# A change to a kernel

A Trainium2 kernel in raw Bass. Each change is traced through the code before it is run; then its result is given, and at the end why.

## The inputs

From the reference program:

~~~python
kernel_name = 'mk_conv_preact_d1_conv_nchw256_r2_ec796a'
_drawn_inputs = setup_inputs
def setup_inputs(seed: int=0):
    np.random.seed(seed)
    _w = jnp.asarray
    def _rec_inputs():
        import jax
        import jax.numpy as jnp
        _gk = jax.random.key(seed)
        x = -0.0002928 + 1 * jax.random.normal(jax.random.fold_in(_gk, 1), (4, 128, 32, 32), jnp.float32)
        return x
    x = _rec_inputs()
    def _L0_conv_setup():
        import jax, jax.numpy as jnp
        import numpy as np
        THRESHOLD = 10.0
        K = 24
        EPS = 1e-09
        BN_EPS = 1e-05
        key = jax.random.key(seed)
        k0, k1, k2, k3 = jax.random.split(key, 4)
        B, C, H, W = (4, 128, 32, 32)
        x = jax.random.normal(k0, (B, C, H, W), jnp.float32)
        fc_w = jax.random.normal(k1, (C, C), jnp.float32) * (1.0 / np.sqrt(C))
        fc_b = jax.random.normal(k2, (C,), jnp.float32) * 0.01
        dist_w = jax.random.normal(k3, (32, C), jnp.float32) * (1.0 / np.sqrt(C))
        bn_gamma = jnp.ones((C,), jnp.float32)
        bn_beta = jnp.zeros((C,), jnp.float32)
        return {'x': x, 'fc_w': fc_w, 'fc_b': fc_b, 'dist_w': dist_w, 'bn_gamma': bn_gamma, 'bn_beta': bn_beta}
    _L0_conv_all = _L0_conv_setup()
    _L0_conv_in = {k: v for k, v in _L0_conv_all.items() if k in ('fc_w', 'fc_b', 'dist_w', 'bn_gamma', 'bn_beta')}
    del _L0_conv_all
    return {'x': x, 'L0_conv_fc_w': _L0_conv_in['fc_w'], 'L0_conv_fc_b': _L0_conv_in['fc_b'], 'L0_conv_dist_w': _L0_conv_in['dist_w'], 'L0_conv_bn_gamma': _L0_conv_in['bn_gamma'], 'L0_conv_bn_beta': _L0_conv_in['bn_beta']}
def setup_inputs(seed=0):
    import zlib
    import numpy as np
    out = dict(_drawn_inputs(seed))
    spreads = {'L0_conv_bn_gamma': (1.0, 0.2), 'L0_conv_bn_beta': (0.0, 0.1)}
    factors = {}
    for name, (base, spread) in spreads.items():
        noise = np.random.default_rng([zlib.crc32(name.encode()), seed]).standard_normal(out[name].shape)
        drawn = base * np.exp(spread * noise) if base else spread * noise
        out[name] = jnp.asarray(drawn.astype(out[name].dtype))
    for name, factor in factors.items():
        out[name] = (out[name] * factor).astype(out[name].dtype)
    return out
~~~

## The kernel

This version passes the check below. Parts that the changes do not touch are left out, as marked.

~~~python
from contextlib import ExitStack
import concourse.bass as bass
from concourse import mybir
from concourse.alu_op_type import AluOpType as ALU
import numpy as np
ACT = mybir.ActivationFunctionType
AX = mybir.AxisListType
F32 = mybir.dt.float32
BF16 = mybir.dt.bfloat16
I32 = mybir.dt.int32
P = 128
B, C, N, E = 4, 128, 1024, 32
TILES = N // P
ALL = B * TILES
HALF = N // 2
TH = TILES // 2
PIECES = 3
NEAREST = 24
CHUNK = 64
CHUNKS = N // CHUNK
GROUP = 4
GN_EPS, BN_EPS, DEG_EPS = 1e-5, 1e-5, 1e-9
assert GN_EPS == BN_EPS
KEYS = 8
HS = TILES
SIGNS = 3
THRS = 4
LAG = 2
AHEAD = 5
X_STEP, EMB_STEP, EMB_FIRST = 3, 6, 1
T_BLOCKS = HALF // (C + 1)
T_BANKS = -(-TILES // T_BLOCKS)
ROWS = E + 2
SECOND = P // 2
LAST_IN = -float(np.nextafter(np.float32(100), np.float32(200))) / 2
FIRST_OUT = -float(np.nextafter(np.float32(-2 * LAST_IN), np.float32(200))) / 2
FULL = N - 2 * NEAREST
UNDER = P * FULL - 0.5
UNDER_BITS = int(np.float32(UNDER).view(np.int32))
KEY_SCALE = float(np.nextafter(np.float32(1), np.float32(0)))
SELF_NOISE = 2.0 ** -11
SELF_MOST = 49.0
LOWEST = -3.0e38
HIGHEST = -1.0e-20
C_GROUP, C_IDENT, C_SQ, C_LR = 0, P, 2 * P, 3 * P
C_ONE = C_LR + 4
C_END = C_ONE + 1
# ... lines 48 to 52 left out
    for row in (0, SECOND):
# ... lines 54 to 59 left out
def halves():
    return [(h, slice(h * HALF, (h + 1) * HALF)) for h in range(2)]
def build(nc, x, fc_wT, fc_b, dist_wide, gamma, beta, const, norm_rows, inv_rows, out):
    ctx = ExitStack()
    with ctx:
        def sb(name, shape, dt=F32):
            return ctx.enter_context(nc.sbuf_tensor(name, shape, dt))
        def ps(name, shape, dt=F32):
            return ctx.enter_context(nc.psum_tensor(name, shape, dt))
        def sem(name):
            return ctx.enter_context(nc.semaphore(name))
# ... lines 71 to 73 left out
        cst = sb("cst", [P, C_END])
# ... lines 75 to 91 left out
        right = sb("right", [P, 2, N])
        nsq = sb("nsq", [P, B, TILES])
        vast = sb("vast", [P, TILES])
        noise = sb("noise", [P, B, TILES])
        x32 = sb("x32", [P, N])
        xr32 = sb("xr32", [P, N])
        xp = sb("xp", [P, 2, TILES, PIECES * C + 1], BF16)
        key = sb("key", [P, KEYS, N])
        cand = sb("cand", [P, 2, CHUNKS, 8])
        cwork = sb("cwork", [P, 2, CHUNKS * 8])
        top = sb("top", [P, 3, 8])
        thr = sb("thr", [P, THRS])
        low = sb("low", [P, THRS])
        least = sb("least", [P, THRS])
        work = sb("work", [P, N])
        sign = sb("sign", [P, SIGNS, N], BF16)
        H = sb("H", [P, HS, N], BF16)
        HT = sb("HT", [P, 2, TILES, N], BF16)
        cs = sb("cs", [P, B, TILES])
        picked = sb("picked", [P, 1])
        rdv = sb("rdv", [P, B, TILES])
# ... lines 113 to 116 left out
        dvb = sb("dvb", [P, 2, N])
# ... lines 118 to 122 left out
        pg = ps("pg", [P, 2, HALF])
        pt = ps("pt", [P, T_BANKS, HALF])
        po = ps("po", [P, 2, HALF])
        misc = ps("misc", [P, HALF])
        names = ("const_in d_in w_in x_in0 x_in1 x_in23 out_done setup ones_cols gstat gmean gdm gvar gsd gscale "
                 "xn0_ready xn_ready filled drained e_sq n_filled l_made r_made norm_out norm_in x_hi x_res x_mid "
                 "x_lo limited signed lowered flagged flag_read clipped key_used h_ready h_used t_scaled t_hi t_res "
                 "t_mid t_lo rdv_ready rdv_out dvb_in spread dvb_made o_ready o_used y_ready step slow_step stats_done bn_sd "
                 "bn_affine silu_done summed filler_set").split()
        s = {n: sem("s_" + n) for n in names}
        ht_in = [sem(f"s_ht_in{t}") for t in range(TILES)]
        def x_cols(b, t, q, wide=C):
            at = q * C + (q > 0)
            return xp[:, b % 2, t, at:at + wide]
        T_GROUPS = [[(0, 3), (3, 1)], [(4, 2), (6, 2)]]
        g_sums = [misc, misc, po[:, 0, :]]
        block = ctx.enter_context(nc.Block())
        first_pairs = [("emb", 0, 0), ("key", 0, 0), ("key", 0, 1), ("x", 0, 0), ("key", 0, 2), ("key", 0, 3),
                       ("key", 0, 4)]
        def pairs_of_step(b, t):
            got = []
            k = b * TILES + t + AHEAD
            if k < ALL:
                got.append(("key", k // TILES, k % TILES))
            if t == X_STEP and b + 1 < B:
                got.append(("x", b + 1, 0))
            if b == 0 and t == EMB_FIRST:
                got.append(("emb", 1, 0))
            if t == EMB_STEP and b + 2 < B:
                got.append(("emb", b + 2, 0))
            return got
        pair = {f: p for p, f in enumerate(first_pairs + [f for b in range(B) for t in range(TILES)
                                                           for f in pairs_of_step(b, t)])}
        GATHER = {}
        for b in range(1, B):
            for t in range(3, TILES):
                GATHER[b, t] = (b - 1, 10 if b == B - 1 and t > 3 else 8)
            if b + 1 < B:
                GATHER[b + 1, 0] = (b - 1, 8)
        def parts(b):
            return [(0, HALF), (HALF, 3 * HALF // 2), (3 * HALF // 2, N)] if b == B - 1 else [(0, HALF), (HALF, N)]
        def out_bank(b, i):
            a, z = parts(b)[i]
            return ([pg[:, 0, :], pg[:, 1, :], misc] if b == B - 1 else [po[:, 0, :], po[:, 1, :]])[i][:, 0:z - a]
        SILUS = [(b, a, z) for b in range(B) for a, z in ([(0, HALF), (HALF, N)] if b == 0 else
                                                          parts(b) if b == B - 1 else [(0, N)])]
        SUMS = [(b, a, z) for b in range(B) for a, z in parts(b)]
        def silus_before(b, z):
            return 1 + [sb == b and sa < z <= sz for sb, sa, sz in SILUS].index(True)
        @block.sync
        def _(sp):
            sp.dma_start(x_sb[:, 0, 0:HALF], x[0, :, 0:HALF]).then_inc(s["x_in0"], 16)
            sp.dma_start(cst[:, :], const).then_inc(s["const_in"], 16)
            sp.wait_ge(s["x_in0"], 32)
            sp.dma_start(x_sb[:, 1, :], x[1]).then_inc(s["x_in1"], 16)
            sp.dma_start(x_sb[:, 2:B, :], x[2:B].rearrange("b c n -> c b n")).then_inc(s["x_in23"], 16)
            def norms_out(b):
                sp.wait_ge(s["r_made"], 2 * (b + 1))
                sp.dma_start(norm_rows[b:b + 1, :], right[E:E + 1, b % 2, :]).then_inc(s["norm_out"], 16)
            def norms_in(b):
                sp.wait_ge(s["norm_out"], 16 * (b + 1))
                sp.dma_start(nsq[:, b, :], norm_rows[b, :].rearrange("(t p) -> p t", p=P),
                             allow_slow_non_contiguous=True).then_inc(s["norm_in"], 16)
            def inverse_out(b):
                sp.wait_ge(s["rdv_ready"], b + 1)
                sp.dma_start(inv_rows[b, :].rearrange("(t p) -> p t", p=P), rdv[:, b, :],
                             allow_slow_non_contiguous=True).then_inc(s["rdv_out"], 16)
            def inverse_in(b):
                if b > 1:
                    sp.wait_ge(s["o_used"], 2 * (b - 1))
                sp.wait_ge(s["rdv_out"], 16 * (b + 1))
                sp.dma_start(dvb[:, b % 2, :], inv_rows[b:b + 1, :].to_broadcast([P, N])).then_inc(s["dvb_in"], 16)
            def transpose(b, t):
                k = b * TILES + t
                if t == 0 and b > 1:
                    sp.wait_ge(s["o_ready"], 2 * (b - 1))
                sp.wait_ge(s["h_ready"], k + 1)
                sp.dma_start_transpose(HT[:, b % 2, :, t * P:(t + 1) * P], H[:, k % HS, :])\
                    .then_inc(ht_in[t], 16)
# ... lines 202 to 204 left out
            norms_in(1)
            for b in range(B):
                for t in range(TILES):
                    transpose(b, t)
                    if b > 0 and t == 0:
                        inverse_in(b - 1)
                    if t == EMB_STEP - 1 and b + 2 < B:
                        norms_out(b + 2)
                    if t == EMB_STEP and b + 2 < B:
                        norms_in(b + 2)
                    if t == TILES - 1 and b < B - 1:
                        inverse_out(b)
            for i, (b, a, z) in enumerate(SUMS):
                sp.wait_ge(s["summed"], i + 1)
                sp.dma_start(out[b, :, a:z], y[:, b, a:z]).then_inc(s["out_done"], 16)
            sp.wait_ge(s["out_done"], 16 * len(SUMS))
        @block.tensor
        def _(pe):
# ... lines 223 to 225 left out
            def group_means(k, a, z):
                pe.wait_ge(s["gstat"], k + 1)
                pe.matmul(g_sums[k][:, 0:z - a], group, gn_mv[:, a:z, 0], start=True, stop=True).then_inc(s["gmean"], 1)
            def group_variances(k, a, z):
                pe.wait_ge(s["gdm"], k + 1)
                pe.matmul(g_sums[k][:, B:B + z - a], group, gn_q[:, a:z], start=True, stop=True).then_inc(s["gvar"], 1)
            def bank_free(p, h):
                if p > 0:
                    pe.wait_ge(s["drained"], 2 * (p - 1) + h + 1)
            def embed(b):
                p = pair["emb", b, 0]
                if b == 0:
                    pe.wait_ge(s["d_in"], 16)
                else:
                    pe.wait_ge(s["xn_ready"], b)
                for h, cols in halves():
                    if b == 0:
                        pe.wait_ge(s["xn0_ready"], h + 1)
                    bank_free(p, h)
                    pe.matmul(pg[:, h, :], dW[:, :], xn[:, b, cols], start=True, stop=False,
                              skip_group_check=True).then_inc(s["filled"], 1)
            def norms(b):
                for h, cols in halves():
                    rows = slice(h * SECOND, h * SECOND + E)
                    pe.wait_ge(s["e_sq"], 2 * b + h + 1)
                    pe.matmul(pg[:, h, :], sqsum[rows, :], esq[rows, cols], start=False, stop=True,
                              skip_group_check=True).then_inc(s["n_filled"], 1)
            def fill_x(b):
                p = pair["x", b, 0]
                if b == 0:
                    pe.wait_ge(s["w_in"], 16 * 4)
                for h, _ in halves():
                    bank_free(p, h)
                    for i in range(TH):
                        n = h * HALF + i * P
                        mm = pe.matmul(pg[:, h, i * C:(i + 1) * C], xn[:, b, n:n + P], wT[:, :], start=True, stop=True,
                                       skip_group_check=True)
                    mm.then_inc(s["filled"], 1)
            def fill_key(b, t):
                p = pair["key", b, t]
                for h, cols in halves():
                    if t == 0:
                        pe.wait_ge(s["r_made"], 2 * b + h + 1)
                        pe.wait_ge(s["l_made"], 2 * b + 1)
                    if t == TH and h == 0:
                        pe.wait_ge(s["l_made"], 2 * b + 2)
                    bank_free(p, h)
                    rows = slice(h * SECOND, h * SECOND + ROWS)
                    pe.matmul(pg[:, h, :], left[rows, b % 2, t * P:(t + 1) * P], right[rows, b % 2, cols],
                              start=True, stop=True).then_inc(s["filled"], 1)
            def flag(k):
                pe.wait_ge(s["lowered"], k + 1)
                if k > 0:
                    pe.wait_ge(s["flag_read"], k)
                pe.matmul(misc[0:1, 0:1], low[:, k % THRS:k % THRS + 1], cst[:, C_ONE:C_ONE + 1], start=True,
                          stop=True).then_inc(s["flagged"], 1)
            def scatter(k):
                b, t = divmod(k, TILES)
                if t == 0:
                    pe.wait_ge(s["x_lo"], 2 * (b + 1))
                    if b == 0:
                        pe.wait_ge(s["ones_cols"], 1)
                    if b > 0:
                        pe.wait_ge(s["t_scaled"], 2 * b)
                pe.wait_ge(s["h_ready"], k + 1)
                for j in range(TILES):
                    lhs = H[:, k % HS, j * P:(j + 1) * P]
                    at = j % T_BLOCKS * (C + 1)
                    for q in range(PIECES):
                        wide = C + 1 if q == 0 else C
                        mm = pe.matmul(pt[:, j // T_BLOCKS, at:at + wide], lhs, x_cols(b, t, q, wide),
                                       start=(t == 0 and j % T_BLOCKS == 0 and q == 0),
                                       stop=(t == TILES - 1 and q == PIECES - 1), skip_group_check=True)
                mm.then_inc(s["h_used"], 1)
            gathered = [0] * B
            def gather(b, n):
                for i in range(gathered[b], gathered[b] + n):
                    part, q, j = i // (PIECES * TILES), i // TILES % PIECES, i % TILES
                    a, z = parts(b)[part]
                    if i == 0:
                        for t in range(TILES):
                            pe.wait_ge(ht_in[t], 16 * (b + 1))
                        if b == B - 1:
                            pe.wait_ge(s["drained"], 2 * len(pair))
                            pe.wait_ge(s["flag_read"], ALL)
                    if q == 0 and j == 0 and 0 < b < B - 1:
                        pe.wait_ge(s["o_used"], 2 * (b - 1) + part + 1)
                    if part == 0 and j % TH == 0:
                        pe.wait_ge(s[("t_hi", "t_mid", "t_lo")[q]], 2 * b + j // TH + 1)
                    mm = pe.matmul(out_bank(b, part), tp[:, b % 2, q, j * C:(j + 1) * C],
                                   HT[:, b % 2, j, a:z], start=(j == 0 and q == 0),
                                   stop=(j == TILES - 1 and q == PIECES - 1), skip_group_check=True)
                    if q == PIECES - 1 and j == TILES - 1:
                        mm.then_inc(s["o_ready"], 1)
                gathered[b] += n
            def spread_inverse(b):
                pe.wait_ge(s["rdv_ready"], b + 1)
                for h in range(2):
                    pe.wait_ge(s["o_used"], 2 * (b - 1) + h + 1)
                    for i in range(TH):
                        t = h * TH + i
                        mm = pe.matmul(po[:, h, i * P:(i + 1) * P], rdv[:, b, t:t + 1].to_broadcast([P, P]), ident,
                                       start=True, stop=True, skip_group_check=True)
                    mm.then_inc(s["spread"], 1)
            def keep_busy(n):
                for i in range(n):
                    pe.matmul(po[:, i % 2, :], filler[:, 0:P], filler[:, :], start=True, stop=True,
                              skip_group_check=True)
            pe.wait_ge(s["filler_set"], 1)
            keep_busy(12)
# ... lines 336 to 346 left out
            fill_key(0, 1)
            keep_busy(2)
            fill_x(0)
            fill_key(0, 2)
            keep_busy(3)
            fill_key(0, 3)
            keep_busy(3)
            fill_key(0, 4)
            keep_busy(3)
            for b in range(B):
                for t in range(TILES):
                    k = b * TILES + t
                    for kind, bb, tt in pairs_of_step(b, t):
                        if kind == "key":
                            fill_key(bb, tt)
                        if kind == "x":
                            fill_x(bb)
                        if kind == "emb":
                            embed(bb)
                    if k == EMB_FIRST:
                        norms(1)
                    if k <= LAG:
                        keep_busy(3)
                    if k > LAG:
                        scatter(k - LAG - 1)
                    if (b, t) in GATHER:
                        gather(*GATHER[b, t])
                    if t == EMB_STEP and b + 2 < B:
                        norms(b + 2)
                    if k > 0:
                        flag(k - 1)
                    if k == 2:
                        group_means(2, 2, B)
                    if k == 3:
                        group_variances(2, 2, B)
            scatter(ALL - 3)
            flag(ALL - 1)
            scatter(ALL - 2)
            scatter(ALL - 1)
            spread_inverse(B - 1)
            gather(B - 1, len(parts(B - 1)) * PIECES * TILES)
        @block.scalar
        def _(act):
# ... lines 390 to 397 left out
            def group_sd(k, a, z):
                act.wait_ge(s["gvar"], k + 1)
                act.activation(gn_sd[:, a:z], g_sums[k][:, B:B + z - a], ACT.Sqrt, bias=eps_col[:, :]).then_inc(s["gsd"], 1)
            def squares(b):
                p = pair["emb", b, 0]
                for h, cols in halves():
                    act.wait_ge(s["filled"], 2 * p + h + 1)
                    act.activation(esq[:, cols], pg[:, h, :], ACT.Square).then_inc(s["e_sq"], 1)
            def operands(b):
                for h, cols in halves():
                    act.wait_ge(s["n_filled"], 2 * b + h + 1)
                    if b > 1:
                        act.wait_ge(s["norm_out"], 16 * (b - 1))
                    act.activation(left[:, b % 2, cols], pg[:, h, :], ACT.Identity, scale=cst[:, C_LR:C_LR + 1],
                                   bias=cst[:, C_LR + 1:C_LR + 2]).then_inc(s["l_made"], 1)
                    if b > 0:
                        act.activation(right[:, b % 2, cols], pg[:, h, :], ACT.Identity, scale=cst[:, C_LR + 2:C_LR + 3],
                                       bias=cst[:, C_LR + 3:C_LR + 4]).then_inc(s["r_made"], 1)
                for h in range(2):
                    act.wait_ge(s["l_made"], 2 * b + h + 1)
                    act.wait_ge(s["r_made"], 2 * b + h + 1)
                    act.sem_inc(s["drained"], 1)
            def drain_x(b):
                p = pair["x", b, 0]
                for h, cols in halves():
                    act.wait_ge(s["filled"], 2 * p + h + 1)
                    if b > 0:
                        act.wait_ge(s["x_lo"], 2 * (b - 1) + h + 1)
                    if b > 1:
                        act.wait_ge(s["h_used"], TILES * (b - 1))
                    act.activation(x32[:, cols], pg[:, h, :], ACT.Copy).then_inc(s["x_hi"], 1)
                    act.wait_ge(s["x_hi"], 4 * b + 2 * h + 1)
                    act.sem_inc(s["drained"], 1)
                    act.activation(x_cols(b, slice(h * TH, (h + 1) * TH), 0),
                                   x32[:, cols].rearrange("p (t c) -> p t c", c=C), ACT.Copy).then_inc(s["x_hi"], 1)
            def x_middle(b):
                for h in range(2):
                    act.wait_ge(s["x_res"], 2 * b + h + 1)
                    act.activation(x_cols(b, slice(h * TH, (h + 1) * TH), 1),
                                   xr32[:, h * HALF:(h + 1) * HALF].rearrange("p (t c) -> p t c", c=C),
                                   ACT.Copy).then_inc(s["x_mid"], 1)
            def drain_key(b, t):
                p = pair["key", b, t]
                k = b * TILES + t
                for h, cols in halves():
                    act.wait_ge(s["filled"], 2 * p + h + 1)
                    if h == 0 and k >= KEYS:
                        act.wait_ge(s["key_used"], k - KEYS + 1)
                    act.activation(key[:, k % KEYS, cols], pg[:, h, :], ACT.Copy).then_inc(s["drained"], 1)
            def mark(k):
                b, t = divmod(k, TILES)
                act.wait_ge(s["limited"], k + 1)
                if k >= SIGNS:
                    act.wait_ge(s["clipped"], k - SIGNS + 1)
                act.activation(sign[:, k % SIGNS, :], key[:, k % KEYS, :], ACT.Sign, scale=-KEY_SCALE,
                               bias=thr[:, k % THRS:k % THRS + 1], accum_out=cs[:, b, t:t + 1]).then_inc(s["signed"], 1)
            def t_high(b):
                for h, cols in halves():
                    act.wait_ge(s["t_scaled"], 2 * b + h + 1)
                    if h == 0 and b > 1:
                        act.wait_ge(s["o_ready"], 2 * (b - 1))
                    act.activation(tp[:, b % 2, 0, cols], t32[:, cols], ACT.Copy).then_inc(s["t_hi"], 1)
            def t_middle(b):
                for h, cols in halves():
                    act.wait_ge(s["t_res"], 2 * b + h + 1)
                    act.activation(tp[:, b % 2, 1, cols], tr32[:, cols], ACT.Copy).then_inc(s["t_mid"], 1)
            def spread_copy(b):
                for h, cols in halves():
                    act.wait_ge(s["spread"], h + 1)
                    act.activation(dvb[:, b % 2, cols], po[:, h, :], ACT.Copy).then_inc(s["dvb_made"], 1)
            group_sd(0, 0, 1)
            squares(0)
            operands(0)
            drain_key(0, 0)
            group_sd(1, 1, 2)
            drain_key(0, 1)
            drain_x(0)
            drain_key(0, 2)
            x_middle(0)
            drain_key(0, 3)
            drain_key(0, 4)
            for b in range(B):
                for t in range(TILES):
                    k = b * TILES + t
                    if k == 4:
                        group_sd(2, 2, B)
                    if k > 0:
                        mark(k - 1)
                    for kind, bb, tt in pairs_of_step(b, t):
                        if kind == "key":
                            drain_key(bb, tt)
                        if kind == "x":
                            drain_x(bb)
                        if kind == "emb":
                            squares(bb)
                            operands(bb)
                    if t == X_STEP + 1 and b + 1 < B:
                        x_middle(b + 1)
                    if b > 0 and t == 2:
                        t_high(b - 1)
                    if b > 0 and t == 3:
                        t_middle(b - 1)
            mark(ALL - 1)
            t_high(B - 1)
            t_middle(B - 1)
            spread_copy(B - 1)
            act.wait_ge(s["stats_done"], 1)
            act.activation(bn_s[:, 0:1], bn_mv[:, 1:2], ACT.Sqrt, bias=eps_col[:, :]).then_inc(s["bn_sd"], 1)
# ... lines 506 to 510 left out
        def _(pool):
            pool.memset(filler[:, :], 1.0).then_inc(s["filler_set"], 1)
            pool.memset(eps_col[:, :], GN_EPS).then_inc(s["setup"], 1)
            def normalise(b):
                pool.tensor_scalar(xn[:, b, :], x_sb[:, b, :], gn_nm[:, b:b + 1], gn_rs[:, b:b + 1],
                                   ALU.add, ALU.mult).then_inc(s["xn_ready"], 1)
            def x_tiles(a, h):
                return a[:, h * HALF:(h + 1) * HALF].rearrange("p (t c) -> p t c", c=C)
            def x_piece(b, h, q):
                return x_cols(b, slice(h * TH, (h + 1) * TH), q)
            def x_residual(b):
                for h in range(2):
                    pool.wait_ge(s["x_hi"], 4 * b + 2 * h + 2)
                    pool.tensor_tensor(x_tiles(xr32, h), x_tiles(x32, h), x_piece(b, h, 0), ALU.subtract)\
                        .then_inc(s["x_res"], 1)
            def x_low(b):
                for h in range(2):
                    pool.wait_ge(s["x_mid"], 2 * b + h + 1)
                    pool.tensor_tensor(x_piece(b, h, 2), x_tiles(xr32, h), x_piece(b, h, 1), ALU.subtract)\
                        .then_inc(s["x_lo"], 1)
            def t_residual(b):
                for h, cols in halves():
                    pool.wait_ge(s["t_hi"], 2 * b + h + 1)
                    pool.tensor_tensor(tr32[:, cols], t32[:, cols], tp[:, b % 2, 0, cols], ALU.subtract)\
                        .then_inc(s["t_res"], 1)
            def t_low(b):
                for h, cols in halves():
                    pool.wait_ge(s["t_mid"], 2 * b + h + 1)
                    pool.tensor_tensor(tp[:, b % 2, 2, cols], tr32[:, cols], tp[:, b % 2, 1, cols], ALU.subtract)\
                        .then_inc(s["t_lo"], 1)
            def residual(b, h):
                pool.wait_ge(s["o_used"], 2 * b + h + 1)
                pool.tensor_tensor(y[:, b, h * HALF:(h + 1) * HALF], prod[:, h, :], xn[:, b, h * HALF:(h + 1) * HALF],
                                   ALU.add).then_inc(s["y_ready"], 1)
            def adjacency(k):
                b, t = divmod(k, TILES)
                pool.wait_ge(s["signed"], k + 1)
                if k >= THRS:
                    pool.wait_ge(s["flagged"], k - THRS + 1)
                pool.tensor_scalar(low[:, k % THRS:k % THRS + 1], cs[:, b, t:t + 1], float(FULL), -float(N), ALU.min,
                                   ALU.max).then_inc(s["lowered"], 1)
                if k >= HS:
                    pool.wait_ge(s["h_used"], k - HS + 1)
                    pool.wait_ge(ht_in[k % HS], 16 * (k // HS))
                pool.tensor_scalar(H[:, k % HS, :], sign[:, k % SIGNS, :], -1.0, -0.5, ALU.add, ALU.mult)\
                    .then_inc(s["clipped"], 1)
# ... lines 557 to 561 left out
            pool.wait_ge(s["const_in"], 16)
            pool.tensor_copy(ident_b[:, :], cst[:, C_IDENT:C_IDENT + P]).then_inc(s["setup"], 1)
            for b in range(B):
                for t in range(TILES):
# ... lines 566 to 568 left out
                    if k == EMB_STEP - 1:
                        pool.wait_ge(s["gscale"], 3)
                        pool.wait_ge(s["x_in23"], 16)
                        normalise(2)
                    if k == EMB_STEP:
                        normalise(3)
                    if t == X_STEP and b + 1 < B:
                        x_residual(b + 1)
                    if t == X_STEP + 1 and b + 1 < B:
                        x_low(b + 1)
                    if b > 0 and t == 2:
                        t_residual(b - 1)
                    if b > 0 and t == 3:
                        t_low(b - 1)
                    if b > 0 and t == 6:
                        residual(b - 1, 0)
                    if b > 1 and t == 1:
                        residual(b - 2, 1)
            adjacency(ALL - 1)
            residual(B - 2, 1)
        @block.vector
        def _(dve):
            chain = [0]
            def signal(ins):
                chain[0] += 1
                ins.then_inc(s["step"], 1)
                return chain[0]
            def link(ins):
                dve.wait_ge(s["step"], signal(ins))
            def group_stats(a, z):
                for b in range(a, z):
                    for h in range(2):
                        ins = dve.bn_stats(gn_stats[:, b, h, :], x_sb[:, b, h * HALF:(h + 1) * HALF])
                return signal(ins)
            def group_moments(a, z):
                for b in range(a, z):
                    ins = dve.bn_aggr(gn_mv[:, b, :], gn_stats[:, b, :, :])
                ins.then_inc(s["gstat"], 1)
            def group_scale(k, a, z):
                dve.wait_ge(s["gmean"], k + 1)
                dve.tensor_tensor(gn_dm[:, a:z], gn_mv[:, a:z, 0], g_sums[k][:, 0:z - a], ALU.subtract)
                link(dve.tensor_scalar(gn_nm[:, a:z], g_sums[k][:, 0:z - a], -1.0, None, ALU.mult))
                link(dve.tensor_tensor(gn_q[:, a:z], gn_dm[:, a:z], gn_dm[:, a:z], ALU.mult))
                dve.tensor_tensor(gn_q[:, a:z], gn_q[:, a:z], gn_mv[:, a:z, 1], ALU.add).then_inc(s["gdm"], 1)
            def group_inverse(k, a, z):
                dve.wait_ge(s["gsd"], k + 1)
                dve.reciprocal(gn_rs[:, a:z], gn_sd[:, a:z]).then_inc(s["gscale"], 1)
            def self_noise(b):
                dve.wait_ge(s["norm_in"], 16 * (b + 1))
                link(dve.tensor_scalar(vast[:, :], nsq[:, b, :], -SELF_MOST / SELF_NOISE, LOWEST, ALU.is_lt, ALU.mult))
                link(dve.scalar_tensor_tensor(noise[:, b, :], nsq[:, b, :], SELF_NOISE, vast[:, :], ALU.mult, ALU.add))
                link(dve.tensor_scalar(noise[:, b, :], noise[:, b, :], HIGHEST, None, ALU.min))
            def candidates(k, chunks):
                if 0 in chunks:
                    dve.wait_ge(s["drained"], 2 * pair["key", k // TILES, k % TILES] + 2)
                for c in chunks:
                    ins = dve.max(cand[:, k % 2, c, :], key[:, k % KEYS, c * CHUNK:(c + 1) * CHUNK])
                if CHUNKS - 1 in chunks:
                    signal(ins)
            def limit(k):
                b, t = divmod(k, TILES)
                def ahead(first, end):
                    if k + 1 < ALL:
                        candidates(k + 1, range(first, end))
# ... lines 633 to 642 left out
                        dve.wait_ge(s["step"], replaced)
                        src = dst
                if k == 0:
                    self_noise(0)
                dve.tensor_scalar(thr[:, k % THRS:k % THRS + 1], top[:, 2, 7:8], LAST_IN, noise[:, b, t:t + 1],
                                  ALU.max, ALU.min).then_inc(s["limited"], 1)
                if k >= LAG:
                    read_flag(k - LAG)
                ahead(10, CHUNKS)
            def read_flag(k):
                dve.wait_ge(s["flagged"], k + 1)
                dve.tensor_copy(least[0:1, k % THRS:k % THRS + 1], misc[0:1, 0:1]).then_inc(s["flag_read"], 1)
            def release(k):
                dve.wait_ge(s["flag_read"], k + 1)
                dve.wait_ge(s["clipped"], k + 1)
                under = dve.value_load(least[0:1, k % THRS:k % THRS + 1].bitcast(I32))
                with dve.If(under < UNDER_BITS):
                    pick(k)
                with dve.Else():
                    dve.nop()
                dve.sem_inc(s["h_ready"], 1)
                dve.sem_inc(s["key_used"], 1)
            def pick(k):
                b, t = divmod(k, TILES)
                keyc = key[:, k % KEYS, :]
                steps = [0]
                def then(ins):
                    steps[0] += 1
                    ins.then_inc(s["slow_step"], 1)
                    dve.wait_ge(s["slow_step"], steps[0])
                then(dve.tensor_scalar(keyc, keyc, 0.0, FIRST_OUT, ALU.min, ALU.max))
                src = keyc
                for r in range(3):
                    then(dve.max(top[:, r, :], src))
                    then(dve.match_replace(work[:, :], top[:, r, :], src, FIRST_OUT))
                    src = work[:, :]
                then(dve.tensor_tensor(H[:, k % HS, :], keyc, work[:, :], ALU.is_gt))
                blk = H[:, k % HS, t * P:(t + 1) * P]
                then(dve.tensor_tensor(blk, blk, ident_b[:, :], ALU.max))
                then(dve.tensor_reduce(picked[:, :], H[:, k % HS, :], AX.X, ALU.add))
                then(dve.tensor_scalar(cs[:, b, t:t + 1], picked[:, :], -2.0, float(N), ALU.mult, ALU.add))
                dve.sem_clear(s["slow_step"])
            def scale_t(b):
                dve.wait_ge(s["h_used"], TILES * (b + 1))
                if b > 0:
                    dve.wait_ge(s["t_lo"], 2 * b)
                full = TILES // T_BLOCKS
                for js, banks, n in ((slice(0, full * T_BLOCKS), slice(0, full), T_BLOCKS),
                                     (slice(full * T_BLOCKS, TILES), slice(full, T_BANKS), TILES - full * T_BLOCKS)):
                    cols = pt[:, banks, C:n * (C + 1):C + 1]
                    ins = dve.tensor_scalar(rde[:, js].rearrange("p (a n) -> p a n", n=n), cols, DEG_EPS, None, ALU.max)
                link(ins)
                link(dve.reciprocal(rde[:, :], rde[:, :]))
                for h, groups in enumerate(T_GROUPS):
                    for j, n in groups:
                        blocks = pt[:, j // T_BLOCKS, j % T_BLOCKS * (C + 1):(j % T_BLOCKS + n) * (C + 1)]
                        ins = dve.tensor_tensor(t32[:, j * C:(j + n) * C].rearrange("p (j c) -> p j c", c=C),
                                                blocks.rearrange("p (j c) -> p j c", c=C + 1)[:, :, 0:C],
                                                rde[:, j:j + n].unsqueeze(2).to_broadcast([P, n, C]), ALU.mult)
                    ins.then_inc(s["t_scaled"], 1)
# ... lines 703 to 711 left out
            def invert_dv(b):
                link(dve.tensor_scalar(rdv[:, b, :], cs[:, b, :], -0.5, N / 2, ALU.mult, ALU.add))
                link(dve.tensor_scalar(rdv[:, b, :], rdv[:, b, :], DEG_EPS, None, ALU.max))
                dve.reciprocal(rdv[:, b, :], rdv[:, b, :]).then_inc(s["rdv_ready"], 1)
            def out_part(b, i):
                a, z = parts(b)[i]
                dve.wait_ge(s["o_ready"], 2 * b + i + 1)
                if b > 0:
                    dve.wait_ge(s["y_ready"], 2 * (b - 1) + a // HALF + 1)
                if b < B - 1:
                    dve.wait_ge(s["dvb_in"], 16 * (b + 1))
                else:
                    dve.wait_ge(s["dvb_made"], a // HALF + 1)
                dve.tensor_tensor(prod[:, a // HALF, a % HALF:a % HALF + z - a],
                                  out_bank(b, i), dvb[:, b % 2, a:z], ALU.mult)\
                    .then_inc(s["o_used"], 1)
            def y_stats(b, h):
                dve.wait_ge(s["y_ready"], 2 * b + h + 1)
                return dve.bn_stats(bn_st[:, 2 * b + h, :], y[:, b, h * HALF:(h + 1) * HALF])
            dve.memset(xp[:, :, :, C:C + 1], 1.0).then_inc(s["ones_cols"], 1)
            dve.wait_ge(s["x_in0"], 32)
            dve.wait_ge(s["step"], group_stats(0, 1))
# ... lines 734 to 751 left out
            for b in range(B):
                for t in range(TILES):
# ... lines 754 to 761 left out
                        dve.wait_ge(s["step"], group_stats(2, B))
                        group_moments(2, B)
                    if k == 2:
                        group_scale(2, 2, B)
                    if k == 4:
                        group_inverse(2, 2, B)
                    if k >= LAG:
                        release(k - LAG)
                    if b > 0 and t == LAG - 1:
                        invert_dv(b - 1)
                    if b > 0 and t == LAG:
                        scale_t(b - 1)
                    if b > 0 and t == 6:
                        out_part(b - 1, 0)
                    if b > 1 and t == 1:
                        out_part(b - 2, 1)
                    if b > 1 and t == 3:
                        y_stats(b - 2, 0)
                        y_stats(b - 2, 1)
            for k in range(ALL - LAG, ALL):
                read_flag(k)
                release(k)
            invert_dv(B - 1)
            out_part(B - 2, 1)
            scale_t(B - 1)
            split_last_t(B - 1)
            for h in range(2):
                y_stats(B - 2, h)
            for i, (a, z) in enumerate(parts(B - 1)):
                out_part(B - 1, i)
                dve.wait_ge(s["o_used"], 2 * (B - 1) + i + 1)
                link(dve.tensor_tensor(y[:, B - 1, a:z], prod[:, a // HALF, a % HALF:a % HALF + z - a],
                                       xn[:, B - 1, a:z], ALU.add))
# ... lines 795 to 809 left out
def kernel(x, L0_conv_fc_w, L0_conv_fc_b, L0_conv_dist_w, L0_conv_bn_gamma, L0_conv_bn_beta):
# ... lines 811 to 825 left out
    args = [nc.dram_tensor(k, a.shape, mybir.dt.from_np(a.dtype), kind="ExternalInput").ap()
            for k, a in arrays.items()]
    out = nc.dram_tensor("out", (B, C, N), F32, kind="ExternalOutput").ap()
    norm_rows = nc.dram_tensor("norm_rows", (B, N), F32, kind="Internal").ap()
    inv_rows = nc.dram_tensor("inv_rows", (B, N), F32, kind="Internal").ap()
# ... lines 831 to 834 left out
~~~

## The check

Each version is built for the chip and then run in the instruction-level simulator with its race detector on. The run must end, and the outputs must be finite and agree with the reference within bounds. A version can fail by a data race, a semaphore race, a deadlock, NaN or inf, wrong values, a read of memory that it has not written, or a refusal by the build. The simulator fills memory that was never written with NaN and refuses most reads of bytes that still belong to an earlier tile.

## Change 1, to the kernel above

~~~diff
--- before.py
+++ after.py
@@ -25,9 +25,12 @@
 HS = TILES
 SIGNS = 3
 THRS = 4
-LAG = 2
-AHEAD = 5
-X_STEP, EMB_STEP, EMB_FIRST = 3, 6, 1
+FLAGS = 4
+XBUFS = 3
+LAG = 3
+AHEAD = 4
+X_STEP, EMB_STEP, EMB_FIRST = 1, 6, 1
+T_STEP = LAG + 1
 T_BLOCKS = HALF // (C + 1)
 T_BANKS = -(-TILES // T_BLOCKS)
 ROWS = E + 2
@@ -95,14 +98,14 @@
         noise = sb("noise", [P, B, TILES])
         x32 = sb("x32", [P, N])
         xr32 = sb("xr32", [P, N])
-        xp = sb("xp", [P, 2, TILES, PIECES * C + 1], BF16)
+        xp = sb("xp", [P, XBUFS, TILES, PIECES * C + 1], BF16)
         key = sb("key", [P, KEYS, N])
         cand = sb("cand", [P, 2, CHUNKS, 8])
         cwork = sb("cwork", [P, 2, CHUNKS * 8])
         top = sb("top", [P, 3, 8])
         thr = sb("thr", [P, THRS])
         low = sb("low", [P, THRS])
-        least = sb("least", [P, THRS])
+        least = sb("least", [P, 1])
         work = sb("work", [P, N])
         sign = sb("sign", [P, SIGNS, N], BF16)
         H = sb("H", [P, HS, N], BF16)
@@ -133,12 +136,17 @@
         ht_in = [sem(f"s_ht_in{t}") for t in range(TILES)]
         def x_cols(b, t, q, wide=C):
             at = q * C + (q > 0)
-            return xp[:, b % 2, t, at:at + wide]
+            return xp[:, b % XBUFS, t, at:at + wide]
         T_GROUPS = [[(0, 3), (3, 1)], [(4, 2), (6, 2)]]
+        def flag_at(k):
+            row = k % FLAGS * (P // FLAGS)
+            return misc[row:row + 1, 0:1]
+        def least_at(k):
+            row = k % FLAGS * (P // FLAGS)
+            return least[row:row + 1, 0:1]
         g_sums = [misc, misc, po[:, 0, :]]
         block = ctx.enter_context(nc.Block())
-        first_pairs = [("emb", 0, 0), ("key", 0, 0), ("key", 0, 1), ("x", 0, 0), ("key", 0, 2), ("key", 0, 3),
-                       ("key", 0, 4)]
+        first_pairs = [("emb", 0, 0), ("key", 0, 0), ("key", 0, 1), ("x", 0, 0), ("key", 0, 2), ("key", 0, 3)]
         def pairs_of_step(b, t):
             got = []
             k = b * TILES + t + AHEAD
@@ -155,15 +163,17 @@
                                                            for f in pairs_of_step(b, t)])}
         GATHER = {}
         for b in range(1, B):
-            for t in range(3, TILES):
-                GATHER[b, t] = (b - 1, 10 if b == B - 1 and t > 3 else 8)
+            for t in range(T_STEP, TILES):
+                GATHER[b, t] = (b - 1, (12, 14, 12, 10)[t - T_STEP] if b == B - 1 else 8)
             if b + 1 < B:
-                GATHER[b + 1, 0] = (b - 1, 8)
+                GATHER[b + 1, 0] = GATHER[b + 1, 1] = (b - 1, 8)
+        RELEASE = {k: [k - LAG] if k >= LAG else [] for k in range(ALL)}
+        RELEASE.update({ALL - 3: [ALL - 6, ALL - 5], ALL - 2: [ALL - 4, ALL - 3], ALL - 1: [ALL - 2], ALL: [ALL - 1]})
         def parts(b):
             return [(0, HALF), (HALF, 3 * HALF // 2), (3 * HALF // 2, N)] if b == B - 1 else [(0, HALF), (HALF, N)]
         def out_bank(b, i):
             a, z = parts(b)[i]
-            return ([pg[:, 0, :], pg[:, 1, :], misc] if b == B - 1 else [po[:, 0, :], po[:, 1, :]])[i][:, 0:z - a]
+            return (pt if b == B - 1 else po)[:, i, 0:z - a]
         SILUS = [(b, a, z) for b in range(B) for a, z in ([(0, HALF), (HALF, N)] if b == 0 else
                                                           parts(b) if b == B - 1 else [(0, N)])]
         SUMS = [(b, a, z) for b in range(B) for a, z in parts(b)]
@@ -208,9 +218,9 @@
                     transpose(b, t)
                     if b > 0 and t == 0:
                         inverse_in(b - 1)
-                    if t == EMB_STEP - 1 and b + 2 < B:
+                    if t == TILES - LAG and b + 2 < B:
                         norms_out(b + 2)
-                    if t == EMB_STEP and b + 2 < B:
+                    if t == TILES - LAG + 1 and b + 2 < B:
                         norms_in(b + 2)
                     if t == TILES - 1 and b < B - 1:
                         inverse_out(b)
@@ -246,7 +256,7 @@
                               skip_group_check=True).then_inc(s["filled"], 1)
             def norms(b):
                 for h, cols in halves():
-                    rows = slice(h * SECOND, h * SECOND + E)
+                    rows = slice(h * SECOND, h * SECOND + E) if b > 0 else slice(0, SECOND)
                     pe.wait_ge(s["e_sq"], 2 * b + h + 1)
                     pe.matmul(pg[:, h, :], sqsum[rows, :], esq[rows, cols], start=False, stop=True,
                               skip_group_check=True).then_inc(s["n_filled"], 1)
@@ -270,14 +280,14 @@
                     if t == TH and h == 0:
                         pe.wait_ge(s["l_made"], 2 * b + 2)
                     bank_free(p, h)
-                    rows = slice(h * SECOND, h * SECOND + ROWS)
+                    rows = slice(h * SECOND, (h + 1) * SECOND)
                     pe.matmul(pg[:, h, :], left[rows, b % 2, t * P:(t + 1) * P], right[rows, b % 2, cols],
                               start=True, stop=True).then_inc(s["filled"], 1)
             def flag(k):
                 pe.wait_ge(s["lowered"], k + 1)
-                if k > 0:
-                    pe.wait_ge(s["flag_read"], k)
-                pe.matmul(misc[0:1, 0:1], low[:, k % THRS:k % THRS + 1], cst[:, C_ONE:C_ONE + 1], start=True,
+                if k >= FLAGS:
+                    pe.wait_ge(s["flag_read"], k - FLAGS + 1)
+                pe.matmul(flag_at(k), low[:, k % THRS:k % THRS + 1], cst[:, C_ONE:C_ONE + 1], start=True,
                           stop=True).then_inc(s["flagged"], 1)
             def scatter(k):
                 b, t = divmod(k, TILES)
@@ -305,9 +315,6 @@
                     if i == 0:
                         for t in range(TILES):
                             pe.wait_ge(ht_in[t], 16 * (b + 1))
-                        if b == B - 1:
-                            pe.wait_ge(s["drained"], 2 * len(pair))
-                            pe.wait_ge(s["flag_read"], ALL)
                     if q == 0 and j == 0 and 0 < b < B - 1:
                         pe.wait_ge(s["o_used"], 2 * (b - 1) + part + 1)
                     if part == 0 and j % TH == 0:
@@ -321,10 +328,10 @@
             def spread_inverse(b):
                 pe.wait_ge(s["rdv_ready"], b + 1)
                 for h in range(2):
-                    pe.wait_ge(s["o_used"], 2 * (b - 1) + h + 1)
+                    pe.wait_ge(s["drained"], 2 * (len(pair) - 1) + h + 1)
                     for i in range(TH):
                         t = h * TH + i
-                        mm = pe.matmul(po[:, h, i * P:(i + 1) * P], rdv[:, b, t:t + 1].to_broadcast([P, P]), ident,
+                        mm = pe.matmul(pg[:, h, i * P:(i + 1) * P], rdv[:, b, t:t + 1].to_broadcast([P, P]), ident,
                                        start=True, stop=True, skip_group_check=True)
                     mm.then_inc(s["spread"], 1)
             def keep_busy(n):
@@ -351,35 +358,35 @@
             keep_busy(3)
             fill_key(0, 3)
             keep_busy(3)
-            fill_key(0, 4)
-            keep_busy(3)
             for b in range(B):
                 for t in range(TILES):
                     k = b * TILES + t
+                    normed = 1 if k == EMB_FIRST + 1 else b + 2 if t == EMB_STEP + 1 and b + 2 < B else 0
+                    if normed:
+                        norms(normed)
                     for kind, bb, tt in pairs_of_step(b, t):
-                        if kind == "key":
+                        if kind == "key" and not normed:
                             fill_key(bb, tt)
+                    for kk in RELEASE[k - 1] if k > 0 else []:
+                        scatter(kk)
+                    for kind, bb, tt in pairs_of_step(b, t):
                         if kind == "x":
                             fill_x(bb)
                         if kind == "emb":
                             embed(bb)
-                    if k == EMB_FIRST:
-                        norms(1)
+                    if k > 0:
+                        flag(k - 1)
+                    if (b, t) in GATHER:
+                        gather(*GATHER[b, t])
+                    for kind, bb, tt in pairs_of_step(b, t):
+                        if kind == "key" and normed:
+                            fill_key(bb, tt)
                     if k <= LAG:
                         keep_busy(3)
-                    if k > LAG:
-                        scatter(k - LAG - 1)
-                    if (b, t) in GATHER:
-                        gather(*GATHER[b, t])
-                    if t == EMB_STEP and b + 2 < B:
-                        norms(b + 2)
-                    if k > 0:
-                        flag(k - 1)
                     if k == 2:
                         group_means(2, 2, B)
                     if k == 3:
                         group_variances(2, 2, B)
-            scatter(ALL - 3)
             flag(ALL - 1)
             scatter(ALL - 2)
             scatter(ALL - 1)
@@ -423,8 +430,8 @@
                     act.wait_ge(s["filled"], 2 * p + h + 1)
                     if b > 0:
                         act.wait_ge(s["x_lo"], 2 * (b - 1) + h + 1)
-                    if b > 1:
-                        act.wait_ge(s["h_used"], TILES * (b - 1))
+                    if b >= XBUFS:
+                        act.wait_ge(s["h_used"], TILES * (b - XBUFS + 1))
                     act.activation(x32[:, cols], pg[:, h, :], ACT.Copy).then_inc(s["x_hi"], 1)
                     act.wait_ge(s["x_hi"], 4 * b + 2 * h + 1)
                     act.sem_inc(s["drained"], 1)
@@ -464,7 +471,7 @@
             def spread_copy(b):
                 for h, cols in halves():
                     act.wait_ge(s["spread"], h + 1)
-                    act.activation(dvb[:, b % 2, cols], po[:, h, :], ACT.Copy).then_inc(s["dvb_made"], 1)
+                    act.activation(dvb[:, b % 2, cols], pg[:, h, :], ACT.Copy).then_inc(s["dvb_made"], 1)
             group_sd(0, 0, 1)
             squares(0)
             operands(0)
@@ -475,7 +482,6 @@
             drain_key(0, 2)
             x_middle(0)
             drain_key(0, 3)
-            drain_key(0, 4)
             for b in range(B):
                 for t in range(TILES):
                     k = b * TILES + t
@@ -483,6 +489,14 @@
                         group_sd(2, 2, B)
                     if k > 0:
                         mark(k - 1)
+                    if b > 0 and t == T_STEP:
+                        t_high(b - 1)
+                    if b > 0 and t == T_STEP + 1:
+                        t_middle(b - 1)
+                    if k == EMB_FIRST + 1:
+                        operands(1)
+                    if t == EMB_STEP + 1 and b + 2 < B:
+                        operands(b + 2)
                     for kind, bb, tt in pairs_of_step(b, t):
                         if kind == "key":
                             drain_key(bb, tt)
@@ -490,13 +504,8 @@
                             drain_x(bb)
                         if kind == "emb":
                             squares(bb)
-                            operands(bb)
                     if t == X_STEP + 1 and b + 1 < B:
                         x_middle(b + 1)
-                    if b > 0 and t == 2:
-                        t_high(b - 1)
-                    if b > 0 and t == 3:
-                        t_middle(b - 1)
             mark(ALL - 1)
             t_high(B - 1)
             t_middle(B - 1)
@@ -572,18 +581,19 @@
                         normalise(2)
                     if k == EMB_STEP:
                         normalise(3)
-                    if t == X_STEP and b + 1 < B:
+                    if t == X_STEP + 1 and b + 1 < B:
                         x_residual(b + 1)
-                    if t == X_STEP + 1 and b + 1 < B:
+                    if t == X_STEP + 2 and b + 1 < B:
                         x_low(b + 1)
-                    if b > 0 and t == 2:
+                    if b > 0 and t == T_STEP:
                         t_residual(b - 1)
-                    if b > 0 and t == 3:
+                    if b > 0 and t == T_STEP + 1:
                         t_low(b - 1)
-                    if b > 0 and t == 6:
-                        residual(b - 1, 0)
-                    if b > 1 and t == 1:
+                    if b > 1 and t == 0:
+                        residual(b - 2, 0)
+                    if b > 1 and t == 3:
                         residual(b - 2, 1)
+            residual(B - 2, 0)
             adjacency(ALL - 1)
             residual(B - 2, 1)
         @block.vector
@@ -646,16 +656,16 @@
                     self_noise(0)
                 dve.tensor_scalar(thr[:, k % THRS:k % THRS + 1], top[:, 2, 7:8], LAST_IN, noise[:, b, t:t + 1],
                                   ALU.max, ALU.min).then_inc(s["limited"], 1)
-                if k >= LAG:
-                    read_flag(k - LAG)
+                for kk in RELEASE[k]:
+                    read_flag(kk)
                 ahead(10, CHUNKS)
             def read_flag(k):
                 dve.wait_ge(s["flagged"], k + 1)
-                dve.tensor_copy(least[0:1, k % THRS:k % THRS + 1], misc[0:1, 0:1]).then_inc(s["flag_read"], 1)
+                dve.tensor_copy(least_at(k), flag_at(k)).then_inc(s["flag_read"], 1)
             def release(k):
                 dve.wait_ge(s["flag_read"], k + 1)
                 dve.wait_ge(s["clipped"], k + 1)
-                under = dve.value_load(least[0:1, k % THRS:k % THRS + 1].bitcast(I32))
+                under = dve.value_load(least_at(k).bitcast(I32))
                 with dve.If(under < UNDER_BITS):
                     pick(k)
                 with dve.Else():
@@ -765,20 +775,20 @@
                         group_scale(2, 2, B)
                     if k == 4:
                         group_inverse(2, 2, B)
-                    if k >= LAG:
-                        release(k - LAG)
+                    for kk in RELEASE[k]:
+                        release(kk)
                     if b > 0 and t == LAG - 1:
                         invert_dv(b - 1)
                     if b > 0 and t == LAG:
                         scale_t(b - 1)
-                    if b > 0 and t == 6:
+                    if b > 0 and t == TILES - 1:
                         out_part(b - 1, 0)
-                    if b > 1 and t == 1:
+                    if b > 1 and t == 2:
                         out_part(b - 2, 1)
-                    if b > 1 and t == 3:
+                    if b > 1 and t == 5:
                         y_stats(b - 2, 0)
                         y_stats(b - 2, 1)
-            for k in range(ALL - LAG, ALL):
+            for k in RELEASE[ALL]:
                 read_flag(k)
                 release(k)
             invert_dv(B - 1)
~~~

### Trace

1. The diff in order.
- Constants: `LAG` 2→3, `AHEAD` 5→4, `X_STEP` 3→1; new `FLAGS`, `XBUFS`, `T_STEP` = 4.
- `xp` goes from 2 to 3 slots; `least` becomes `[P, 1]`.
- `flag_at`/`least_at` use rows 0, 32, 64, 96 of `misc`/`least`.
- `first_pairs` loses key 4; `GATHER` and `RELEASE` are new schedules.
- `out_bank` for the last batch moves from `pg`/`misc` to `pt`.
- Norm transfers are written as `TILES - LAG` = 5 and 6, the same values as before.
- `norms` and `fill_key` use 64 contraction rows.
- `gather` loses two waits; `spread_inverse` moves from `po` to `pg` with a new wait.
- The tensor loop is reordered, with norms one step after embed and `keep_busy(3)` while `k <= LAG`.
- Scalar, pool and vector steps for t, x, residual, out parts and release move.

2. Flags. `flag(k)` waits `flag_read >= k - 3` before it reuses a row, so flag 4 waits for the read of flag 0. Flags 0 to 3 lie in different 32-partition quadrants. The Trainium skill's PSUM page says two engines may access different quadrants of one bank at once, and that `first_mm` clears only the quadrants written. `least_at(k)` is overwritten only after `release(k-4)`, which is earlier on the same vector queue. Closed.

3. Ring slots with LAG 3.
- `limit(k)` writes `thr[k%4]`, last read by `mark(k-4)`. `release(k-4)` ran at vector step k-1 and waited on `clipped`, which follows `signed`.
- Key k+4 is drained at scalar step k and waits `key_used >= k-3`, given by `release(k-4)` at vector step k-1.
Both fit exactly.

4. RELEASE and scatter. `RELEASE[28]=[25]`, 29: [26,27], 30: [28,29], 31: [30], 32: [31]. PE in-loop scatters use `RELEASE[0..30]`, then scatter 30 and 31 follow. Each index appears once. At step 30, flags 28 and 29 need PE step 30, which needs only `RELEASE[29]`. No cycle.

5. GATHER sums: batches 0 and 1 get 4·8 + 2·8 = 48; batch 2 gets 12+14+12+10 = 48, and 2·3·8 = 48. At (3,4), matmuls 8 to 11 wait `t_mid`, made at scalar step (3,5) after `mark(28)`; that needs `limited(28)` and older clips, none behind this gather. Part 1 of batch 2 starts at (3,5) and waits `o_used >= 4`, given at vector (3,2). No deadlock.

6. Last output in `pt`. Is `pt` still being read by `scale_t(3)`? The gather's first matmul waits `t_hi >= 7`, which follows the first `t_scaled` of batch 3. That half reads blocks 0 to 2 (bank 0) and block 3 (bank 1), so bank 0 is finished with. Index j=4 waits `t_hi >= 8`, after all of `pt` is read; parts 1 and 2 write banks 1 and 2 later. The removed waits protected `pg` and `misc`, no longer targets. `spread_inverse` waits for the last key pair's drains before writing `pg`. The reuse of `dvb[:,1]` follows `rdv_ready >= 4`, issued after `out_part(1,1)` on the vector queue. The body of split_last_t is left out.

7. Pair order. At k=1: key 5, x 1, emb 1. Scalar drains in that order, finishing emb 1 through `operands(1)` at k=2, before key 6. At t=7, PE runs `norms`, then the deferred `fill_key`, so nothing enters `pg` between embed and its accumulation. Widened contraction rows should be zero padding, since the embedding must leave rows 32 and 33 clear for the norms; the constants are left out.

8. Does the early `fill_x(1)` wait for `xn[:,1]`? Previously `embed(1)` at k=1 held `pe.wait_ge(s["xn_ready"], b)` before the x fill at k=3. Now x precedes emb in `pairs_of_step(0,1)`, and `fill_x(1)` waits only on `bank_free`. The remaining chain goes through `x_middle(0)`, which waits on `x_res` from the pool. It covers `normalise(1)` only if that call precedes `x_residual(0)` in pool lines that are left out. Suspicious but open.

9. `keep_busy` at k=3. It writes `po[:, i % 2, :]`, so `keep_busy(3)` writes bank 0, bank 1, bank 0, all 512 columns, with no wait of its own. Group sum 2 lives at `g_sums[2] = po[:, 0, :]`. With LAG 2, the last busy filler ran at k=2, followed by `group_means(2, 2, B)` at the end of that step, and k=3 ran only `group_variances`. With LAG 3, PE's order is:
- k=2: `keep_busy(3)`, `group_means(2, 2, B)` into `po[:,0,0:2]`, `gmean` → 3;
- k=3: `fill_key(0,7)`, `flag(2)`, `keep_busy(3)` over `po[:,0,:]`, and only then `group_variances`, which holds the `gdm` wait.
The vector engine's `group_scale(2, 2, B)` reads `g_sums[2][:, 0:2]` twice, for `gn_dm` and `gn_nm`, after `gmean >= 3`.

10. Does any earlier PE wait prove those reads finished?
- `fill_key(0,7)` waits for key 6's drain, a scalar step 2 event that depends on `mark(1)`, `operands(1)` and its own fill. It needs no `key_used`, as 6 < 8.
- `flag(2)` waits `lowered >= 3`, back through `adjacency(2)` and `mark(2)` to `limited >= 3`, signalled inside `limit(2)`.
Where is `limit(2)` relative to `group_scale(2)`? The vector loop's tail is printed from the group statistics onward and contains no `limit(k)`, so that call is in the omitted top of the body, before `if k == 2: group_scale(2, 2, B)`. So `limited` fires before the two reads are issued. `flag(2)` skips its `flag_read` wait as 2 < 4, `RELEASE[2]` is empty so no scatter waits on `h_ready`, and batch 0 has no gather.
Nothing orders filler write against vector read. The first ordering wait, `gdm >= 3`, comes after the filler. Same bank, same partitions, same columns.

11. Could it also deadlock or give a bad value? `group_scale` still runs, so the signals arrive. If the filler lands first, the means of batches 2 and 3 become filler sums; if it lands during a read, it is a bank collision. Either way the unordered pair exists on every schedule.

12. Space: `xp` grows by 8·385·2 = 6160 bytes per partition; with many buffers unseen the total cannot be formed. `drain_x(3)` waits `h_used >= 8` for the three-slot ring, which is right.

13. Weighing: the filler over `po` bank 0 at k=3 against the vector reads of group sum 2 rests on printed lines and is certain. The missing `xn_ready` wait for `fill_x(1)` is the same kind of fault but depends on omitted lines, and space is a smaller doubt. The version should be stopped by the race detector over PSUM.

Verdict before the run: it fails with a data race (chance of passing: 7 in 100).

### Result

The version failed with a data race.

~~~text
PsumBankConflict: PSUM bank conflict (core 0): PE WRITE(po) and the earlier DVE READ(po) both use PSUM bank 5, partitions 0-31, and nothing orders them: the earlier instruction is DVE instruction #114 and engine PE is only synchronized with DVE instructions through #106.
Prior Instruction I-2493 : DVE TensorScalarPtr out=[dt.float32@gn_nm_set+2:[[4, 128], [1, 2]]] in=[dt.float32@po_set:[[1024, 128], [1, 2]], -1] op0=AluOpType.mult reverse0=False op1=AluOpType.bypass reverse1=False apply_transpose=False is_tensor_scalar_addr=False is_scalar_tensor_tensor=False is_tensor_tensor_scan=False negate_second_output=False  update:S[s_step]++1
Current Instruction I-305 :  PE Matmult out=[dt.float32@po_set:[[1024, 128], [1, 512]]] in=[dt.bfloat16@filler_set:[[512, 128], [1, 512]], dt.bfloat16@filler_set:[[512, 128], [1, 128]]] start_tensor_calc=True stop_tensor_calc=True tile_size=(128, 128) tile_position=(0, 0) 
~~~

## Trying a fix

Steps 9 and 10 found it: the PE write I-305 is `keep_busy(3)` at k=3, unordered with I-2493, DVE's #114, the `gn_nm` read; PE is synchronized through #106. Fillers must stop at k=2. Step 8's bare `fill_x(1)` gets the `xn_ready` wait too.

~~~diff
--- before.py
+++ after.py
@@ -263,4 +263,6 @@
             def fill_x(b):
                 p = pair["x", b, 0]
+                if b > 0:
+                    pe.wait_ge(s["xn_ready"], b)
                 if b == 0:
                     pe.wait_ge(s["w_in"], 16 * 4)
@@ -382,5 +384,5 @@
                         if kind == "key" and normed:
                             fill_key(bb, tt)
-                    if k <= LAG:
+                    if k < LAG:
                         keep_busy(3)
                     if k == 2:
~~~

With LAG at 3, `k < LAG` runs fillers at 0, 1 and 2, all before `group_means(2, 2, B)` on the same queue. Bank 0 of `po` is next written by `gather(0, 8)`, whose `t_hi` wait follows `group_sd(2, 2, B)`. The added wait cannot bring a cycle at k=1, since `embed(1)` needs the same count directly afterwards. Later faults, in the omitted `split_last_t` or the norm transfers, could still show, but the printed schedules agree. Chance of passing: 80 in 100.

The patched version passed the check.

The run confirms that fillers ending at k=2 cure the race; the patched version was not run on a chip. They give up the k=3 filler. The `xn_ready` hunk was not tested alone and may only add order. "Fillers must stop at k=2": fillers in `po` bank 1 alone would also spare the sums. "next written by `gather(0, 8)`": `group_variances(2, 2, B)` writes that bank first, at k=3, after its `gdm` wait. "The added wait cannot bring a cycle": the new wait stands before the matmuls and signals of `fill_x(1)`, and the wait in `embed(1)` stands after them, so the equal count alone does not rule a cycle out. The place of `normalise(1)` is left out; that there is no cycle is shown by the pass.

## Why change 1 failed

In the passing kernel `LAG` = 2 protected the reads: the last filler ran at k=2, before `group_means`. The deciding rule comes from the code, in which nothing keeps a matmul from overwriting unread sums, and from the message. The Trainium skill's PSUM page adds that a TensorE write and a VectorE read meeting in one bank and quadrant raise an error and return wrong data. A chip is therefore exposed to collision or wrong means; not run.

The trace in hindsight. The verdict before the run was right, and steps 9 and 10 decided it. Recounted, one item of step 1 is too wide: `norms` takes 64 contraction rows only for batch 0, since `if b > 0` keeps the E = 32 rows; `fill_key` takes 64 for every batch. The verdict does not rest on it.

Step 10's placing of `limit(2)` before `group_scale` rested on left-out lines; the message's counts fit it.

Step 8's doubt was not what the failing run reported, though that run had passed `fill_x(1)` and `embed(1)` at k=1 before the filler at k=3; the patched version gives `fill_x` an `xn_ready` wait. The place of `normalise(1)` stays unseen. Step 12's space doubt and step 7's reliance on zero padding are settled for the check by the pass. Step 6 left `split_last_t` unseen, and the patched version passes with it.

To carry over. When a constant that sets a pipeline lag also bounds a loop of filler matmuls, rerun the new last trip and check what the filler's PSUM bank holds then, and which wait on that queue proves its readers finished.
